# A change to a kernel

A Trainium2 kernel in raw Bass. Each change is traced through the code before it is run; then its result is given, and at the end why.

## The inputs

From the reference program:

~~~python
kernel_name = 'mk_xattn_seq_d2_seqx_r4_08a0d3'
~~~

The reference program's inputs, by name, type and shape:

~~~text
x: float32 [16, 512, 256]
ctx_768: float32 [16, 64, 192]
L0_xattn_Wqkv: float32 [256, 768]
L0_xattn_Wproj_sa: float32 [256, 256]
L0_xattn_bproj_sa: float32 [256]
L0_xattn_g1: float32 [256]
L0_xattn_b1: float32 [256]
L0_xattn_Wq_ca: float32 [256, 256]
L0_xattn_Wkv_ca: float32 [192, 512]
L0_xattn_Wproj_ca: float32 [256, 256]
L0_xattn_bproj_ca: float32 [256]
L0_xattn_g2: float32 [256]
L0_xattn_b2: float32 [256]
L0_xattn_Wff1: float32 [256, 1024]
L0_xattn_bff1: float32 [1024]
L0_xattn_Wff2: float32 [1024, 256]
L0_xattn_bff2: float32 [256]
L0_xattn_g3: float32 [256]
L0_xattn_b3: float32 [256]
L1_xattn_W_proj: float32 [192, 256]
L1_xattn_b_proj: float32 [256]
L1_xattn_g_state: float32 [256]
L1_xattn_beta_state: float32 [256]
L1_xattn_g_input: float32 [256]
L1_xattn_beta_input: float32 [256]
L1_xattn_g_out: float32 [256]
L1_xattn_beta_out: float32 [256]
L1_xattn_W_u: float32 [512, 256]
L1_xattn_b_u: float32 [256]
L1_xattn_W_r: float32 [512, 256]
L1_xattn_b_r: float32 [256]
L1_xattn_W_n: float32 [512, 256]
L1_xattn_b_n: float32 [256]
~~~

## The kernel

This version passes the check below. Parts that the changes do not touch are left out, as marked.

~~~python
import concourse.bass as bass
from concourse import mybir
from contextlib import ExitStack
def build(nc, x, ctx_768, l0_wqkv, l0_wproj_sa, l0_bproj_sa, l0_g1, l0_b1, l0_wq_ca, l0_wkv_ca, l0_wproj_ca,
          l0_bproj_ca, l0_g2, l0_b2, l0_wff1, l0_bff1, l0_wff2, l0_bff2, l0_g3, l0_b3, l1_w_proj, l1_b_proj,
          l1_g_state, l1_beta_state, l1_g_input, l1_beta_input, l1_g_out, l1_beta_out, l1_w_u, l1_b_u, l1_w_r,
          l1_b_r, l1_w_n, l1_b_n, out):
    f32 = mybir.dt.float32
    f32r = mybir.dt.float32r
    bf16 = mybir.dt.bfloat16
    ALU = mybir.AluOpType
    ACT = mybir.ActivationFunctionType
    AX = mybir.AxisListType
    B, T, D = x.shape
    C, DC = ctx_768.shape[1:]
    DFF = l0_wff1.shape[1]
    P = 128
    H = 16
    DH = D // H
    NT = T // P
    NF = D // P
# ... lines 22 to 26 left out
    NP = H // 2
    QW = 32
    EPS = 1e-5
    ATT_SCALE = float(DH) ** -0.5
    ROUTE_SCALE = float(D) ** -0.5
# ... lines 32 to 35 left out
    with es:
        def sb(name, shape, dt=f32):
            return es.enter_context(nc.sbuf_tensor(name, shape, dt))
        def sb_over(name, shape, dt, name2, shape2, dt2):
            with nc.sbuf_tensor(name, shape, dt) as first:
                pass
            return first, sb(name2, shape2, dt2)
# ... lines 43 to 69 left out
            return cols[:, COLS.index(name), f:f + 1]
        ident = sb("ident", [P, P])
        halves_bf = sb("halves_bf", [P, 2, P], bf16)
# ... lines 73 to 78 stand in the diff
        mv_of = sb("mv", [P, len(NORMS), NT, 2])
        ve_of = sb("ve", [P, len(NORMS), NT])
        rstd_of = sb("rstd", [P, len(NORMS), NT])
        xh = sb("xh", [P, NT, D])
        x_ln = xh
        hT_a = sb("hT_a", [P, NF, T])
        hidden_sb = hT_a
        psnT = hT_a
        hT = sb("hT", [P, NF, T])
        h3_parts, weighed_sb = sb_over("h3_parts", [P, 2, NF, T], f32r, "weighed_sb", [P, 2, 2, T], f32)
        h3_hi, h3_lo = h3_parts[:, 0], h3_parts[:, 1]
        parts = sb("parts", [P, 2, NF, T], f32r)
        part_hi, part_lo = parts[:, 0, :, :], parts[:, 1, :, :]
        q_st = sb("q_st", [P, NP, T], f32r)
        k_st = sb("k_st", [P, NP, T], f32r)
        gT_lo, across = sb_over("gT_lo", [P, NFF, T], f32r, "across", [P, NFF, T], f32)
        q2T = across[:, 0:NF, :]
        att2T = across[:, NF:2 * NF, :]
        nm2_ca = gT_lo[:, 2 * NF, :].rearrange("p (t r a h) -> p t r a h", r=4, a=2, h=H)
        nmT_ca = gT_lo[:, 2 * NF + 1, :]
        v_sa = sb("v_sa", [P, NT, (H - 1) * (DH + 1) + QW])
        v_heads = v_sa[:, :, 0:H * (DH + 1)].rearrange("p t (h d) -> p t h d", h=H)
        negm = sb("negm", [P, NT, H])
        negm2 = sb("negm2", [P, NT, H])
# ... lines 103 to 115 left out
        pick = sb("pick", [P, NF, 4, C], f32r)
        v_ca = sb("v_ca", [P, NP, 2 * QW])
        tokT = sb("tokT", [P, NF, C])
        tok = sb("tok", [P, D])
        rmax = sb("rmax", [P, 2 * NT])
        rden = sb("rden", [P, 2 * NT])
        route = turned[:, 0, 0:NT * C].rearrange("p (t c) -> p t c", c=C)
        routeT = turned[:, 0, NT * C:NT * C + 2 * P].rearrange("p (i c) -> p i c", c=P)
        gates = sb("gates", [P, 4, NF, T])
        xT, t_r, t_u, cand = (gates[:, k, :, :] for k in range(4))
        probs2 = gates[:, :, :, :].rearrange("p k f t -> p (k f) t")
        routed = cand.rearrange("p a (b d) -> p (a b) d", d=D)
        y_sb = t_r.rearrange("p a (b d) -> p (a b) d", d=D)
        d_q = nc.dram_tensor("d_q", [2, D, T], f32, kind="Internal").ap()
        d_k = nc.dram_tensor("d_k", [2, D, T], f32, kind="Internal").ap()
        bank = [es.enter_context(nc.psum_tensor(f"bank{k}", [P, 512], f32)) for k in range(3)]
        acc = [es.enter_context(nc.psum_tensor("acc0", [P, 512], f32))]
        wide = [es.enter_context(nc.psum_tensor(f"wide{k}", [P, 2, 512], f32)) for k in range(2)]
        MAX_UNITS = []
# ... lines 135 to 140 stand in the diff
            return [(w[0][0], w[0][1:], int(w[1]) if len(w) > 1 else 0) for w in words]
        NS = NG * NT
        NMAX = len(MAX_UNITS)
        def attend(lo, hi):
            steps = []
            for st in range(lo, hi):
                steps += [("A", "st", st)] if st < NS else []
                steps += [("A", "pv", st - 1)] if st else []
                if st and st % NT == 0:
                    steps += [("A", "norm", st // NT - 1)]
            return steps
        def maxes(lo, hi):
# ... lines 153 to 181 stand in the diff
        PHASES = {name: (j, [x for x in ORDER if x[0] in stages]) for name, (j, stages) in PHASES.items()}
        BEFORE = {"fill0": [], "fill1": ["fill0"], "fill2": ["fill1"], "loop": ["fill2", "loop"],
                  "drain0": ["loop"], "drain1": ["drain0"], "drain2": ["drain1"]}
        PER, S = {}, {}
        def sem(name, per):
            PER[name] = per
            S[name] = es.enter_context(nc.semaphore(name))
        def n(name, b, c):
            j, off = b
            assert off * PER[name] + c > 0, "a wait for nothing"
            return j * PER[name] + (off * PER[name] + c)
# ... lines 193 to 196 left out
        for name, per in [
            ("x_in", 16), ("x_res_in", 16), ("ctx_in", 32),
# ... lines 199 to 205 stand in the diff
            ("max_stacked", 64),
# ... lines 207 to 213 stand in the diff
            ("gelu_done", NFF), ("gelu_hi", NFF), ("gelu_lo", NFF), ("x3_done", NT),
            ("rmax_done", 1), ("rbias_done", 1), ("rexp_done", NT), ("rtotal_done", 1), ("rden_done", 1),
            ("routeT_done", 1), ("routed_done", NT), ("tr_done", NF), ("tu_done", NF), ("rp_done", NF),
# ... lines 217 to 222 left out
        BANK_OF = {
# ... lines 224 to 244 left out
        for g in range(NG):
            BANK_OF["pv2", g] = [(("pv2", g), ("pv2_turned", g + 1))]
        for i in range(2):
            BANK_OF["proj", i] = [(("proj", i), ("x1_done", i + 1))]
            BANK_OF["proj2", i] = [(("proj2", i), ("x2_done", i + 1))]
# ... lines 250 to 255 stand in the diff
            BANK_OF["ff2", t] = [(("ff2", t), ("x3_done", t + 1))]
        BANK_OF["ra", 1] = [(("r", 1), ("tr_done", 2))]
        ACC_OF = {("pv", NT * g): [(("pv", g), ("pv_turned", g + 1))] for g in range(NG)}
        ACC_OF["ra", 0] = [(("r", 0), ("tr_done", 1))]
# ... lines 260 to 266 stand in the diff
        LAST = {}
        FILLS = {}
        for ring, tiles, of in (("bank", bank, BANK_OF), ("acc", acc, ACC_OF), ("wide", wide, WIDE_OF)):
            for phase, (_, steps) in PHASES.items():
# ... lines 271 to 287 left out
        def free(pe, now, b, use):
# ... lines 289 to 292 left out
            else:
                names = []
                for phase in BEFORE[now.phase]:
                    while (phase, ring, k) not in LAST and BEFORE[phase]:
                        phase = BEFORE[phase][0]
# ... lines 298 to 304 left out
        def filled(now, use):
            ring, k, _, _ = PLACE[now.phase, use]
            return S[BY_STEPS[use][0]] if use in BY_STEPS else S[f"{ring}_full{k}"]
        def full(eng, now, use):
            ring, k, _, fills = PLACE[now.phase, use]
            if use in BY_STEPS:
                name, c = BY_STEPS[use]
                eng.wait_ge(S[name], n(name, now.batch("A"), c))
            else:
                j = PHASES[now.phase][0]
                ahead = sum(FILLS.get((phase, ring, k), 0) for phase, (at, _) in PHASES.items()
                            if at < j and phase != "loop")
                name = f"{ring}_full{k}"
                eng.wait_ge(S[name], n(name, (now.j, max(0, min(j, B - 3))), ahead + fills))
            return TILES[ring][k]
# ... lines 320 to 351 left out
        def _(sp):
            loads = {first_in: 0, w_in: 0}
            def load(dst, src, arrived=w_in):
                loads[arrived] += 16
                sp.dma_start(dst, src).then_inc(arrived, 16)
            load(wqkv[:, :, :], l0_wqkv.rearrange("(f p) n -> p f n", p=P), first_in)
            sp.dma_start(x_ln[:, :, :], x_v[0]).then_inc(S["x_in"], 16)
# ... lines 359 to 363 left out
            def load_rest(b, _):
# ... lines 365 to 377 left out
                for dst, w in ((wproj_sa, l0_wproj_sa), (wproj_ca, l0_wproj_ca)):
                    wv = w.rearrange("(q e j d) n -> e j d q n", e=2, j=HG, d=DH)
                    for j in range(HG):
                        for e in range(2):
                            row = j * QW + e * DH
# ... lines 383 to 385 left out
            def load_p(b, _):
                if now.phase == "fill0":
                    return
                if now.phase == "fill1":
                    sp.wait_ge(S["h1"], n("h1", b, 0))
                else:
                    sp.wait_ge(S["h2"], n("h2", now.batch("B"), NF))
                sp.dma_start(x_ln[:, :, :], x_v[b[0] + b[1]]).then_inc(S["x_in"], 16)
            def load_ctx(b, _):
                if now.phase != "fill1":
                    sp.wait_ge(S["ctxT_done"], n("ctxT_done", b, 0))
                for half in range(2):
                    sp.dma_start(ctx_sb[half * C:half * C + C, :], ctx_768[b[0] + b[1]]).then_inc(S["ctx_in"], 16)
            def load_x(b, _):
                if now.phase != "fill1":
                    sp.wait_ge(S["psn_norm"], n("psn_norm", b, 0))
                    sp.wait_ge(S["xT_done"], n("xT_done", b, 0))
                sp.dma_start(xs[:, :, :], x_v[b[0] + b[1]]).then_inc(S["x_res_in"], 16)
            def parts_out(b, name, dram):
                for f in range(NF):
                    for p, part in enumerate(("hi", "lo")):
                        src = (part_hi, part_lo)[p]
# ... lines 408 to 432 stand in the diff
                    row = row_of(part)
                    sp.dma_start(dst[row:row + 1, :, :].bitcast(f32), nmT[part * NP:part * NP + NP, :].bitcast(f32))\
                      .then_inc(S[done], 16)
            run(sp, now, {
# ... lines 437 to 443 stand in the diff
        def _(pool):
            pool.memset(k2_ramp[:], 1.0).then_inc(zeroed, 1)
# ... lines 446 to 448 left out
            pool.memset(neg_half[:, :], -0.5).then_inc(consts, 1)
# ... lines 450 to 469 left out
            pool.affine_select(out=k2_ramp[:, :, :], in_=k2_ramp[:, :, :], compare_op=ALU.is_ge, fill=0.0, base=0,
                               pattern=[[-64, 2], [-DH, 4]], channel_multiplier=1).then_inc(picked, 1)
            pool.wait_ge(picked, 1)
            pool.affine_select(out=k2_ramp[:, :, :], in_=k2_ramp[:, :, :], compare_op=ALU.is_ge, fill=0.0,
                               base=DH - 1, pattern=[[64, 2], [DH, 4]], channel_multiplier=-1).then_inc(picked, 1)
# ... lines 475 to 484 left out
            def root(ln):
                k = NORMS.index(ln)
                def step(b, _):
                    pool.wait_ge(S[f"{ln}_var"], n(f"{ln}_var", b, NT + 1))
                    pool.tensor_tensor(rstd_of[:, k, :], ve_of[:, k, :], neg_half[:, :], ALU.pow)\
                        .then_inc(S[f"{ln}_rstd"], 1)
                return step
            def bias(tile, row, ready, count, done):
                def step(b, _):
                    pool.wait_ge(S[ready], n(ready, b, count))
                    for t in range(NT):
                        last = pool.tensor_tensor(tile[:, t, :], tile[:, t, :], row[:, :], ALU.add)
                    last.then_inc(S[done], 1)
                return step
            def finish(b, _):
# ... lines 500 to 510 left out
                pool.tensor_tensor(mark[:, :], neg_half[:, 0:1], neg_half[:, 0:1], ALU.mult).then_inc(S["y_left"], 1)
# ... lines 512 to 517 left out
        def _(act):
# ... lines 519 to 522 left out
            def turned(use, dst, done, gain, bias):
                def step(b, _):
                    for f in range(NF):
                        ps = full(act, now, (use, f))
                        act.activation(dst[:, f, :], ps[:, :], ACT.Identity, scale=col(gain, f), bias=col(bias, f))\
                           .then_inc(S[done], 1)
# ... lines 529 to 535 left out
            def high(use, before):
                def step(b, _):
                    for f in range(NF):
                        ps = full(act, now, (use, f))
                        ob, own = outs_batch(now, b, use)
                        if ob is not None and f == 0:
                            act.wait_ge(S[f"{before}_lo_done"], n(f"{before}_lo_done", ob, own * NF))
                            act.wait_ge(S[f"{before}_hi_out"], n(f"{before}_hi_out", ob, own * 16 * NF))
                        act.activation(part_hi[:, f, :], ps[:, :], ACT.Copy).then_inc(S[f"{use}_hi_done"], 1)
# ... lines 545 to 551 left out
            def ctx_turned(b, _):
                ps = full(act, now, ("ctxT", 0))
                act.activation(ctxT[:, 0, :], ps[:, 0:P], ACT.Copy)
                act.activation(ctxT[0:CK[1], 1, :], ps[0:CK[1], P:2 * P], ACT.Copy).then_inc(S["ctxT_done"], 1)
            def queries2(b, _):
                for f in range(NF):
                    ps = full(act, now, ("q2", f))
                    act.activation(q2T[:, f, :], ps[:, :], ACT.Copy).then_inc(S["q2_done"], 1)
            def values2(b, _):
                ps = full(act, now, ("v2", 0))
                for e in range(2):
                    rows = slice(e * C, e * C + C)
# ... lines 564 to 571 left out
            def maxima(use, dst, rows, done):
                def step(b, _):
                    ps = full(act, now, (use, 0))
                    act.activation(dst[:, :], ps[0:rows, :], ACT.Copy).then_inc(S[done], 1)
                return step
            def exps(b, st):
# ... lines 578 to 580 left out
                for pr in range(2):
                    ps = full(act, now, ("st", 2 * st + pr))
                    if st >= 2:
                        act.wait_ge(S["pv_used"], n("pv_used", b, st - 1))
                    act.activation(probs[:, st % 2, 2 * pr:2 * pr + 2, kb * P:T], ps[:, :, 0:T - kb * P], ACT.Exp,
                                   scale=ATT_SCALE).then_inc(S["exp_done"], 1)
            def exps2(b, u):
# ... lines 588 to 590 left out
                act.activation(probs2[:, 2 * u:2 * u + 2, :], ps[:, :, :], ACT.Exp,
                               scale=ATT_SCALE).then_inc(S["exp2_done"], 1)
            def gelu(b, f):
                ps = full(act, now, ("ff1", f))
                if f >= 2:
                    act.wait_ge(S["gelu_lo"], n("gelu_lo", b, f - 1))
# ... lines 597 to 602 stand in the diff
                    act.activation(xT[:, f, :], ps[:, :], ACT.Copy).then_inc(S["xT_done"], 1)
            def route_exps(b, _):
                ps = full(act, now, ("route", 0))
                act.wait_ge(S["rbias_done"], n("rbias_done", b, 1))
                for t in range(NT):
                    act.activation(route[:, t, :], ps[:, t * C:t * C + C], ACT.Exp, bias=rmax[:, NT + t:NT + t + 1],
                                   scale=ROUTE_SCALE).then_inc(S["rexp_done"], 1)
            def route_turned(b, _):
# ... lines 611 to 616 stand in the diff
                    act.activation(dst[:, f, :], ps[:, :], ACT.Tanh, scale=0.5, bias=half_bias[:, i, f:f + 1])\
                       .then_inc(S[done], 1)
                return step
            def candidate(b, f):
                ps = full(act, now, ("n", f))
                act.activation(cand[:, f, :], ps[:, :], ACT.Tanh, bias=col("b_n", f)).then_inc(S["cand_done"], 1)
            run(act, now, {
# ... lines 624 to 626 left out
                "ln2T": turned("ln2T", hT, "h2", "g2", "b2"),
                "ln3T": turned_high,
# ... lines 629 to 636 stand in the diff
        def _(dve):
            dve.memset(k_st[:, :, :].bitcast(f32), 1.0).then_inc(consts_dve, 1)
            dve.wait_ge(zeroed, N_ZERO)
            dve.memset(v_heads[:, :, :, DH:DH + 1], 1.0).then_inc(consts_dve, 1)
            dve.memset(v_ca[0:C, :, DH:DH + 1], 1.0).then_inc(consts_dve, 1)
            dve.memset(v_ca[C:2 * C, :, QW + DH:QW + DH + 1], 1.0).then_inc(consts_dve, 1)
# ... lines 643 to 654 left out
            def stat(ln, src, ready=None):
                k = NORMS.index(ln)
                stats, mv, ve = stats_of[:, k], mv_of[:, k], ve_of[:, k]
                def step(b, _):
# ... lines 659 to 670 left out
            def norm(ln, src, dst):
                k = NORMS.index(ln)
                mv, rstd = mv_of[:, k], rstd_of[:, k]
                def step(b, _):
                    dve.wait_ge(S[f"{ln}_rstd"], n(f"{ln}_rstd", b, 1))
                    for t in range(NT):
                        dve.tensor_scalar(dst[:, t, :], src(t), mv[:, t, 0:1], rstd[:, t:t + 1], ALU.subtract,
                                          ALU.mult)\
                           .then_inc(S[f"{ln}_norm"], 1)
                return step
            def low(use, outs):
                def step(b, _):
                    for f in range(NF):
                        dve.wait_ge(S[f"{use}_hi_done"], n(f"{use}_hi_done", b, f + 1))
                        ps = full(dve, now, (use, f))
                        ob, own = outs_batch(now, b, use)
                        if ob is not None and f == 0:
                            dve.wait_ge(S[outs], n(outs, ob, own * 16 * NF))
                        dve.tensor_tensor(part_lo[:, f, :], ps[:, :], part_hi[:, f, :].bitcast(f32), ALU.subtract)\
                           .then_inc(S[f"{use}_lo_done"], 1)
                return step
            def keys2(b, _):
                ps = full(dve, now, ("k2", 0))
                keys = ps[:, 0:NF * C].rearrange("p (f c) -> p f c", f=NF).unsqueeze(2).to_broadcast([P, NF, 4, C])
                rows = k2_rows[:, :].unsqueeze(1).unsqueeze(3).to_broadcast([P, NF, 4, C])
                dve.tensor_tensor(k2_diag[:, :, :, :], keys, rows, ALU.mult).then_inc(S["k2_done"], 1)
            def tokens(b, _):
                ps = full(dve, now, ("tok", 0))
                dve.tensor_tensor(tok[:, :], ps[:, 0:D], btok_row[:, :], ALU.add).then_inc(S["tok_done"], 1)
            def maximum(b, u):
                qb, h, per = MAX_UNITS[u]
                w = (qb + 1) * P
                ps = full(dve, now, ("max", u))
                dve.tensor_reduce(negm[:, qb, h:h + 2 * per].rearrange("p (m e) -> p e m", e=2),
# ... lines 705 to 714 stand in the diff
                    dve.tensor_copy(parts(0), src).then_inc(S[hi_done], 1)
                    dve.wait_ge(S[hi_done], n(hi_done, b, 1))
                    dve.tensor_tensor(parts(1), src, parts(0).bitcast(f32), ALU.subtract).then_inc(S[lo_done], 1)
                return step
            def normalise(use, turned, packed, att, names):
                blocked, inverted, divided, done = names
                blocks = turned.rearrange("p (t r) -> p t r", r=QW)
                pairs = packed.rearrange("p (t e r) -> p e t r", e=2, r=DH)
                def step(b, g):
# ... lines 724 to 728 left out
                    dve.reciprocal(inv[:, :], blocks[:, :, DH]).then_inc(S[inverted], 1)
# ... lines 730 to 739 left out
            def residual(use, src, biased, done):
                def step(b, i):
                    if i == 0:
                        dve.wait_ge(S[biased], n(biased, b, 1))
                    ps = full(dve, now, (use, i))
                    dve.tensor_tensor(xs[:, 2 * i:2 * i + 2, :], ps[:, :].rearrange("p (t d) -> p t d", t=2),
                                      src[:, 2 * i:2 * i + 2, :], ALU.add).then_inc(S[done], 1)
# ... lines 747 to 752 left out
            def route_max(b, _):
                ps = full(dve, now, ("route", 0))
                dve.tensor_reduce(rmax[:, 0:NT], ps[:, 0:NT * C].rearrange("p (t c) -> p t c", t=NT), AX.X, ALU.max,
                                  negate=True).then_inc(S["rmax_done"], 1)
                dve.wait_ge(S["rmax_done"], n("rmax_done", b, 1))
                dve.tensor_scalar(rmax[:, NT:2 * NT], rmax[:, 0:NT], ROUTE_SCALE, None, ALU.mult)\
                   .then_inc(S["rbias_done"], 1)
            def route_sum(b, _):
                dve.wait_ge(S["rexp_done"], n("rexp_done", b, NT))
# ... lines 762 to 774 stand in the diff
                                         op0=ALU.add, op1=ALU.mult).then_inc(S["rp_done"], 1)
            def update(b, f):
                dve.wait_ge(S["cand_done"], n("cand_done", b, f + 1))
                dve.tensor_tensor(cand[:, f, :], cand[:, f, :], xT[:, f, :], ALU.subtract)\
                   .then_inc(S["diff_done"], 1)
                dve.wait_ge(S["diff_done"], n("diff_done", b, f + 1))
                dve.scalar_tensor_tensor(out=t_u[:, f, :], in0=t_u[:, f, :], scalar=1.0, in1=cand[:, f, :],
                                         op0=ALU.add, op1=ALU.mult).then_inc(S["step_done"], 1)
                dve.wait_ge(S["step_done"], n("step_done", b, f + 1))
                dve.scalar_tensor_tensor(out=cand[:, f, :], in0=t_u[:, f, :], scalar=0.5, in1=xT[:, f, :],
                                         op0=ALU.mult, op1=ALU.add).then_inc(S["new_done"], 1)
            def prepare(b, _):
# ... lines 787 to 789 left out
                dve.tensor_scalar(w_n[:, 0:NF, :], w_n[:, 0:NF, :], 0.5, None, ALU.mult).then_inc(prepared, 1)
                for w, (hi, lo) in enumerate(((wff1_hi, wff1_lo), (wff2_hi, wff2_lo))):
                    hi, lo = (part[:, :, :].rearrange("p f n -> p (f n)") for part in (hi, lo))
                    dve.tensor_copy(hi, ff_f32[:, w]).then_inc(prepared, 1)
                    dve.wait_ge(prepared, 2 * w + 2)
                    dve.tensor_tensor(lo, ff_f32[:, w], hi.bitcast(f32), ALU.subtract).then_inc(prepared, 1)
# ... lines 796 to 806 left out
            run(dve, now, {
# ... lines 808 to 810 left out
                "psn_stat": stat("psn", of(xs), ("x3_done", NT)), "psn_norm": norm("psn", of(xs), xh),
                "inn_stat": stat("inn", of(routed), ("routed_done", NT)), "inn_norm": norm("inn", of(routed), xh),
# ... lines 813 to 823 stand in the diff
                "norm2": normalise("pv2", turned[:, 1, :], packed[:, 1, :], att2T,
                                   ("pv2_turned", "sum2_inv", "pv2_divided", "att2_done")),
# ... lines 826 to 832 stand in the diff
            pe.wait_ge(first_in, N_FIRST)
            pe.wait_ge(consts, N_CONST)
# ... lines 835 to 838 left out
            def turn(use, src, ready):
                def step(b, _):
                    for f in range(NF):
                        ps = free(pe, now, b, (use, f))
                        for t in range(NT):
                            if f == 0:
                                pe.wait_ge(S[ready], n(ready, b, t + 1))
                            last = pe.transpose(ps[:, t * P:t * P + P], src[:, t, f * P:f * P + P], ident[:, :])
                        last.then_inc(filled(now, (use, f)), 1)
                return step
            def project_T(use, w, at, rhs, ready):
                def step(b, _):
                    for f in range(NF):
                        ps = free(pe, now, b, (use, f))
                        for kt in range(NF):
                            pe.wait_ge(S[ready], n(ready, b, kt + 1))
                            last = pe.matmul(ps[:, :], w[:, kt, at + f * P:at + f * P + P], rhs[:, kt, :],
                                             start=(kt == 0), stop=(kt == NF - 1))
                        last.then_inc(filled(now, (use, f)), 1)
                return step
            def values(b, i):
# ... lines 860 to 864 left out
                last.then_inc(filled(now, ("v", i)), 1)
            def ctx_turn(b, _):
# ... lines 867 to 870 left out
                last.then_inc(filled(now, ("ctxT", 0)), 1)
            def ctx_features(use, w):
                def step(b, _):
                    ps = free(pe, now, b, (use, 0))
                    pe.wait_ge(S["ctxT_done"], n("ctxT_done", b, 1))
                    for f in range(NF):
                        for c in range(NC):
                            last = pe.matmul(ps[:, f * C:f * C + C], w[0:CK[c], c, f * P:f * P + P],
                                             ctxT[0:CK[c], c, 0:C], start=(c == 0), stop=(c == NC - 1))
                    last.then_inc(filled(now, (use, 0)), 1)
                return step
            def ctx_rows(use, w, at):
                def step(b, _):
                    ps = free(pe, now, b, (use, 0))
                    for c in range(NC):
                        last = pe.matmul(ps[:, 0:D], ctxT[0:CK[c], c, :], w[0:CK[c], c, at:at + D],
                                         start=(c == 0), stop=(c == NC - 1))
# ... lines 888 to 896 stand in the diff
                for i in range(2 * per):
                    e, m, at = i % 2, (h0 + i) // 2, (i // 2) * w
                    pe.matmul(ps[:, e, at:at + w], q_st[64 * e:64 * e + SA_K, m, qb * P:qb * P + P],
                              k_st[64 * e:64 * e + SA_K, m, 0:w], start=(i < 2), stop=False)
                for s in range(2):
                    for e in range(2):
                        rows = slice(64 * e, 64 * e + 64)
                        diagonal = ps[:, e, 0:per * w].rearrange("p (h w) -> p h w", w=w)[:, :, qb * P + 64 * s:w]
                        last = pe.matmul(diagonal, halves_bf[rows, s, :],
                                         mask_bf[rows, s, 64 * s:P].unsqueeze(1).to_broadcast([64, per, P - 64 * s]),
                                         start=False, stop=(s == 1))
                last.then_inc(filled(now, ("max", u)), 1)
            def scores2(b, t):
# ... lines 910 to 922 stand in the diff
                    pe.wait_ge(S[ready], n(ready, b, 1))
                    for t in range(NT):
                        last = pe.transpose(ps[0:rows, t * P:t * P + P], src(t).bitcast(f32), ident[:, :])
                    last.then_inc(filled(now, (use, 0)), 1)
                return step
            def scores_T(b, st):
                g, kb = st // NT, st % NT
                if st == 0:
                    pe.wait_ge(S["max_stacked"], n("max_stacked", b, 64))
                for pr in range(2):
# ... lines 933 to 938 left out
                    for s in range(2):
                        for i in range(2):
                            rows, cols_s = slice(64 * i, 64 * i + 64), slice(64 * s, 64 * s + 64)
                            last = pe.matmul(ps[:, i, cols_s], mask_bf[rows, s, :], halves_bf[rows, s, cols_s],
                                             start=False, stop=(s == 1))
                    last.then_inc(filled(now, ("st", u)), 1)
            def weigh(b, st):
# ... lines 946 to 949 left out
                pe.wait_ge(S["exp_done"], n("exp_done", b, 2 * st + 2))
# ... lines 951 to 954 left out
            def scores2_T(b, u):
                if u == 0:
                    pe.wait_ge(S["nmT2_done"], n("nmT2_done", b, 1))
                ps = free(pe, now, b, ("st2", u))
                f, pair = u // 2, slice(2 * (u % 2), 2 * (u % 2) + 2)
                for g in range(2):
                    rows = slice(64 * g, 64 * g + 64)
                    pe.matmul(ps[:, g, :], k2_diag[rows, f, pair, :].rearrange("p i c -> p (i c)"), q2T[rows, f, :],
                              start=True, stop=False)
                for g in range(2):
                    rows = slice(64 * g, 64 * g + 64)
                    last = pe.matmul(ps[:, g, :], pick[rows, f, pair, :].rearrange("p i c -> p (i c)"),
                                     nmT_ca[rows, :], start=False, stop=True)
                last.then_inc(filled(now, ("st2", u)), 1)
            def weigh2(b, g):
# ... lines 970 to 977 left out
                last.then_inc(filled(now, ("pv2", g)), 1)
            def project_out(use, w, src, done):
                def step(b, i):
                    ps = free(pe, now, b, (use, i))
                    for t in (2 * i, 2 * i + 1):
                        for q in range(NG // 2):
                            if t == 0:
                                pe.wait_ge(S[done], n(done, b, q + 1))
                            last = pe.matmul(ps[:, (t % 2) * D:(t % 2) * D + D], src[:, q, t * P:t * P + P],
                                             w[:, q, :], start=(q == 0), stop=(q == NG // 2 - 1))
                    last.then_inc(filled(now, (use, i)), 1)
                return step
            def hidden(b, f):
# ... lines 991 to 1004 left out
                last.then_inc(filled(now, ("ff1", f)), 1)
            def hidden_out(b, t):
# ... lines 1007 to 1017 left out
                last.then_inc(filled(now, ("ff2", t)), 1)
# ... lines 1019 to 1022 left out
            def route_scores(b, _):
# ... lines 1024 to 1030 left out
                last.then_inc(filled(now, ("route", 0)), 1)
            def route_turn(b, _):
# ... lines 1033 to 1037 left out
                last.then_inc(filled(now, ("routeT", 0)), 1)
            def route_tokens(b, _):
                pe.wait_ge(S["routeT_done"], n("routeT_done", b, 1))
                pe.wait_ge(S["tok_done"], n("tok_done", b, 1))
                for i in range(2):
                    ps = free(pe, now, b, ("routed", i))
                    rows = slice(i * C, i * C + C)
# ... lines 1045 to 1047 left out
                    last.then_inc(filled(now, ("routed", i)), 1)
            def gate(use, w, first, first_ready, kts, starts=True, ends=True):
                def step(b, f):
                    ring, k, _, _ = PLACE[now.phase, (use, f)]
                    ps = free(pe, now, b, (use, f)) if starts else TILES[ring][k]
                    for kt in kts:
                        rhs, ready, c = ((first, first_ready, kt + 1) if kt < NF else (hT, "inn_done", kt - NF + 1))
                        if f == 0:
                            pe.wait_ge(S[ready], n(ready, b, c))
                        last = pe.matmul(ps[:, :], w[:, kt, f * P:f * P + P], rhs[:, kt % NF, :],
                                         start=(starts and kt == kts[0]), stop=(ends and kt == kts[-1]))
                    if ends:
                        last.then_inc(filled(now, (use, f)), 1)
                return step
            def new_turn(b, _):
                for i in range(2):
# ... lines 1064 to 1066 left out
                    for t in (2 * i, 2 * i + 1):
                        for f in range(NF):
                            at = (t % 2) * D + f * P
                            last = pe.transpose(ps[:, at:at + P], cand[:, f, t * P:t * P + P], ident[:, :])
                    last.then_inc(filled(now, ("new", i)), 1)
# ... lines 1072 to 1113 left out
~~~

## The check

Each version is built for the chip and then run in the instruction-level simulator with its race detector on. The run must end, and the outputs must be finite and agree with the reference within bounds. A version can fail by a data race, a semaphore race, a deadlock, NaN or inf, wrong values, a read of memory that it has not written, or a refusal by the build. The simulator fills memory that was never written with NaN and refuses most reads of bytes that still belong to an earlier tile.

## Change 1, to the kernel above

~~~diff
--- before.py
+++ after.py
@@ -73,6 +73,7 @@
         mask_bf = sb("mask_bf", [P, 2, P], bf16)
         neg_half = sb("neg_half", [P, NT])
         mark = sb("mark", [P, 1])
+        table_mark = sb("table_mark", [P, 1])
         xs = sb("xs", [P, NT, D])
         NORMS = ("ln1", "ln2", "ln3", "psn", "inn", "fin")
         stats_of = sb("stats", [P, len(NORMS), NT, 6])
@@ -135,6 +136,7 @@
         for qb in range(NT):
             per = T // ((qb + 1) * P)
             MAX_UNITS += [(qb, h, per) for h in range(0, H, 2 * per)]
+        MAX_UNITS = [u for half in range(2) for u in MAX_UNITS if u[1] // (H // 2) == half]
         ST_UNITS = [(g, kb, pr) for g in range(NG) for kb in range(NT) for pr in range(2)]
         def steps_of(text):
             words = [w.split(".") for w in text.split()]
@@ -153,29 +155,31 @@
             return [("P", "max", u) for u in range(lo, hi)]
         ORDER = (
             steps_of("Bproj.0 Bproj.1 Bln2_stat") + attend(0, 1) + steps_of("Fnew Ffin_stat") + attend(1, 2)
-            + steps_of("Bln2_norm Ffin_norm") + attend(2, 3) + steps_of("BctxT") + attend(3, 4)
-            + steps_of("Bln2T Pload_p Bk2 Bq2 Bv2 Aload_ctx") + attend(4, 5) + steps_of("Bmax2.0 Bmax2.1")
-            + attend(5, 6) + steps_of("Bmax2.2 Bmax2.3 Pln1_stat") + attend(6, 7) + steps_of("Pln1_norm")
-            + attend(7, 8) + steps_of("Bnegm2 Pln1T") + attend(8, 9) + steps_of("Pq Bst2.0 Bst2.1")
-            + attend(9, 10) + steps_of("Bpv2.0 Bpv2.1 Bst2.2 Bst2.3 Bnorm2.0") + attend(10, 11)
-            + steps_of("Bpv2.2 Bnorm2.1 Bpv2.3") + attend(11, 12) + steps_of("Bnorm2.2 Bnorm2.3")
-            + attend(12, 13) + steps_of("Pk") + attend(13, 14) + steps_of("Bproj2.0 Bproj2.1 Bln3_stat")
-            + attend(14, 17) + steps_of("Pstack Pload_rest BtokT Bln3_norm Pv.0 Btok Bln3T Pv.1 Bff1.0"))
+            + steps_of("Bln2_norm BctxT") + attend(2, 4) + steps_of("Ffin_norm")
+            + steps_of("Bln2T Pload_p Bk2 Bq2 Bv2 Aload_ctx") + attend(4, 5) + steps_of("Bmax2.0")
+            + attend(5, 6) + steps_of("Bmax2.1") + attend(6, 7) + steps_of("Bmax2.2")
+            + attend(7, 8) + steps_of("Bmax2.3 Bsplit2 Pln1_stat") + attend(8, 9) + steps_of("Bnegm2 Pln1_norm")
+            + attend(9, 10) + steps_of("Bst2.0 Bst2.1 Pln1T Pq Bpv2.0 Bpv2.1 Bst2.2 Bst2.3") + attend(10, 11) + steps_of("Bnorm2.0 Bnorm2.1")
+            + attend(11, 12) + steps_of("Bpv2.2 Bnorm2.2 Bpv2.3 Bnorm2.3")
+            + attend(12, 13) + steps_of("Pk Pstack0 BtokT") + attend(13, 14) + steps_of("Bproj2.0 Bproj2.1 Bln3_stat") + attend(14, 15) + steps_of("Bln3_norm")
+            + attend(15, 17) + steps_of("Pstack1 Pload_rest Btable_gelu Pv.0 Bln3T Pv.1 Bff1.0"))
         at = 0
         for f in range(1, NFF):
-            hi = at + (f >= 5)
+            hi = at + 1
             ORDER += steps_of(f"Bff1.{f}") + maxes(at, hi)
             at = hi
+        ORDER += steps_of("Btable_exp")
         for t in range(NT):
-            ORDER += steps_of(f"Bff2.{t}") + maxes(at, at + 1)
-            at += 1
-        for text, more in (("Bpsn_stat BxT", 2), ("Broute", 2), ("Bpsn_norm", 1), ("BpsnT", 1), ("BrouteT", 1),
-                           ("Brouted Bra.0 Binn_stat", 1), ("Bra.1 Binn_norm", 1), ("BinnT Aload_x", 1), ("Brb.0", 1),
-                           ("Brb.1", 1), ("Bu.0", 1), ("Bu.1", 1)):
+            hi = at + 1 + (t < NT - 1)
+            ORDER += steps_of(f"Bff2.{t}") + maxes(at, hi)
+            at = hi
+        for text, more in (("BxT Bpsn_stat", 1), ("Broute", 2), ("Bpsn_norm Btok BrouteT", 0), ("BpsnT", 1),
+                           ("Brouted Bra.0 Binn_stat", 1), ("Bra.1 Binn_norm", 1), ("BinnT Aload_x", 0), ("Brb.0", 1),
+                           ("Brb.1", 1), ("Bu.0", 2), ("Psplit Bu.1 Pnegm", 0)):
             hi = min(at + more, NMAX)
             ORDER += steps_of(text) + maxes(at, hi)
             at = hi
-        ORDER += maxes(at, NMAX) + steps_of("Psplit_max Bn.0 Pnegm Bn.1 Abias_a Pprepare")
+        ORDER += steps_of("Bn.0 Bn.1 Abias_a Pprepare")
         AHEAD = {"P": 3, "A": 2, "B": 1, "F": 0}
         PHASES = {"fill0": (-3, "P"), "fill1": (-2, "AP"), "fill2": (-1, "BAP"), "loop": (0, "FBAP"),
                   "drain0": (B - 3, "FBA"), "drain1": (B - 2, "FB"), "drain2": (B - 1, "F")}
@@ -199,7 +203,7 @@
             ("h1", NF), ("h2", NF), ("h3", NF), ("psn_done", NF), ("inn_done", NF), ("xT_done", NF),
             ("q_hi_done", NF), ("k_hi_done", NF), ("q_lo_done", NF), ("k_lo_done", NF),
             ("q_hi_out", 16 * NF), ("q_lo_out", 16 * NF), ("k_hi_out", 16 * NF), ("k_lo_out", 16 * NF),
-            ("q_stacked", 16 * 6), ("k_stacked", 16 * 6),
+            ("q_stacked0", 16 * 6), ("k_stacked0", 16 * 6), ("q_stacked1", 16 * 6), ("k_stacked1", 16 * 6),
             ("v_done", 2), ("ctxT_done", 1), ("k2_done", 1), ("v2_done", 2),
             ("tokT_done", NF), ("tok_done", 1),
             ("max_done", len(MAX_UNITS)), ("nm_hi_done", 1), ("nm_lo_done", 1), ("nmT_done", 1),
@@ -207,7 +211,7 @@
             ("exp_done", len(ST_UNITS)), ("pv_used", NG * NT),
             ("pv_turned", NG), ("sum_inv", NG), ("pv_divided", NG), ("att_done", NG // 2), ("x1_done", 2),
             ("q2_done", NF),
-            ("max2_done", NT), ("nm2_hi_done", 1), ("nm2_lo_done", 1), ("nmT2_done", 1),
+            ("max2_done", 2 * NT), ("nm2_hi_done", 1), ("nm2_lo_done", 1), ("nmT2_done", 1),
             ("exp2_done", NP // 2), ("pv2_turned", NG), ("sum2_inv", NG), ("pv2_divided", NG),
             ("att2_done", NG // 2), ("x2_done", 2),
             ("x_biased", 1), ("x1b_done", 1), ("x2b_done", 1), ("h3_hi_done", NF), ("h3_lo_done", NF),
@@ -250,6 +254,8 @@
             BANK_OF["u", i] = [(("u", i), ("tu_done", i + 1))]
             BANK_OF["n", i] = [(("n", i), ("cand_done", i + 1))]
             BANK_OF["v", i] = [(("v", i), ("v_done", i + 1))]
+        for t in range(NT):
+            BANK_OF["max2", t] = [(("max2", 2 * t + g), ("max2_done", 2 * t + g + 1)) for g in range(2)]
         for f in range(NFF):
             BANK_OF["ff1", f] = [(("ff1", f), ("gelu_hi", f + 1))]
         for t in range(NT):
@@ -260,7 +266,6 @@
         WIDE_OF = {("max", u): [(("max", u), ("max_done", u + 1))] for u in range(len(MAX_UNITS))}
         WIDE_OF.update({("st", st): [(("st", u), ("exp_done", u + 1)) for u in (2 * st, 2 * st + 1)]
                         for st in range(NS)})
-        WIDE_OF.update({("max2", t): [(("max2", t), ("max2_done", t + 1))] for t in range(NT)})
         WIDE_OF.update({("st2", u): [(("st2", u), ("exp2_done", u + 1))] for u in range(NP // 2)})
         BY_STEPS = {("pv", g): ("pv_used", NT * (g + 1)) for g in range(NG)}
         PLACE = {}
@@ -408,25 +413,27 @@
                         sp.wait_ge(S[f"{name}_{part}_done"], n(f"{name}_{part}_done", b, f + 1))
                         sp.dma_start(dram[p, f * P:f * P + P, :], src[:, f, :].bitcast(f32))\
                           .then_inc(S[f"{name}_{part}_out"], 16)
-            def stack(b, name, dram, slots, dst, base_odd):
+            def stack(b, name, half, dram, slots, dst):
+                pairs = slice(half * NP // 2, half * NP // 2 + NP // 2)
                 for p in range(2):
                     out_sem = f"{name}_{('hi', 'lo')[p]}_out"
-                    if name != "q":
-                        sp.wait_ge(S[out_sem], n(out_sem, b, 16 * NF))
+                    sp.wait_ge(S[out_sem], n(out_sem, b, 16 * NF))
                     src = dram[p].rearrange("(m e d) t -> e d m t", e=2, d=DH)
                     for slot in range(3):
                         if slots[slot] == p:
                             for e in range(2):
-                                row = e * base_odd + slot
-                                sp.dma_start(dst[row:row + 3 * DH - slot:3, :, :].bitcast(f32), src[e])\
-                                  .then_inc(S[f"{name}_stacked"], 16)
+                                row = e * P // 2 + slot
+                                sp.dma_start(dst[row:row + 3 * DH - slot:3, pairs, :].bitcast(f32), src[e][:, pairs])\
+                                  .then_inc(S[f"{name}_stacked{half}"], 16)
             Q_SLOTS = (0, 0, 1)
             K_SLOTS = (1, 0, 0)
-            def stack_a(b, _):
-                if now.phase != "fill0":
-                    sp.wait_ge(S["exp_done"], n("exp_done", b, 0))
-                stack(b, "q", d_q, Q_SLOTS, q_st, P // 2)
-                stack(b, "k", d_k, K_SLOTS, k_st, P // 2)
+            def stack_half(half):
+                def step(b, _):
+                    if now.phase != "fill0":
+                        sp.wait_ge(S["exp_done"], n("exp_done", b, (half - 1) * len(ST_UNITS) // 2))
+                    stack(b, "q", half, d_q, Q_SLOTS, q_st)
+                    stack(b, "k", half, d_k, K_SLOTS, k_st)
+                return step
             def maxima(b, ready, done, dst, row_of):
                 sp.wait_ge(S[ready], n(ready, b, 1))
                 for part in range(4):
@@ -437,7 +444,7 @@
                 "load_p": load_p, "load_ctx": load_ctx, "load_x": load_x, "load_rest": load_rest,
                 "q": lambda b, _: parts_out(b, "q", d_q),
                 "k": lambda b, _: parts_out(b, "k", d_k),
-                "stack": stack_a,
+                "stack0": stack_half(0), "stack1": stack_half(1),
                 "negm": lambda b, _: maxima(b, "nmT_done", "max_stacked", q_st, lambda p: p // 2 * 64 + SA_K + p % 2),
             })
         @block.gpsimd
@@ -597,6 +604,10 @@
                 act.activation(hidden_sb[:, f % 2, :], ps[:, :], ACT.Gelu, bias=bff1[:, f:f + 1])\
                    .then_inc(S["gelu_done"], 1)
                 act.activation(gT_hi[:, f, :], ps[:, :], ACT.Gelu, bias=bff1[:, f:f + 1]).then_inc(S["gelu_hi"], 1)
+            def table(function):
+                def step(b, _):
+                    act.activation(table_mark[:, :], neg_half[:, 0:1], function)
+                return step
             def state_turned(b, _):
                 for f in range(NF):
                     ps = full(act, now, ("xT", f))
@@ -611,6 +622,13 @@
                 ps = full(act, now, ("routeT", 0))
                 act.activation(routeT, ps[:, 0:2 * P].rearrange("p (i c) -> p i c", i=2), ACT.Copy)\
                    .then_inc(S["routeT_done"], 1)
+            def routed_norm(b, _):
+                act.wait_ge(S["rden_done"], n("rden_done", b, 1))
+                for i in range(2):
+                    ps = full(act, now, ("routed", i))
+                    for t in (i, i + 2):
+                        act.activation(routed[:, t, :], ps[:, (t // 2) * D:(t // 2) * D + D], ACT.Copy,
+                                       scale=rden[:, NT + t:NT + t + 1]).then_inc(S["routed_done"], 1)
             def gate(i, use, dst, done):
                 def step(b, f):
                     ps = full(act, now, (use, f))
@@ -629,8 +647,8 @@
                 "psnT": turned("psnT", psnT, "psn_done", "g_state", "beta_state"),
                 "innT": turned("innT", hT, "inn_done", "g_input", "beta_input"),
                 "negm": maxima("negmT", nmT, 2 * H, "nmT_done"), "negm2": maxima("negm2T", nmT_ca, P, "nmT2_done"),
-                "st": exps, "st2": exps2,
-                "ff1": gelu, "xT": state_turned, "route": route_exps, "routeT": route_turned,
+                "st": exps, "st2": exps2, "table_exp": table(ACT.Exp), "table_gelu": table(ACT.Gelu),
+                "ff1": gelu, "xT": state_turned, "route": route_exps, "routeT": route_turned, "routed": routed_norm,
                 "rb": gate(0, "r", t_r, "tr_done"), "u": gate(1, "u", t_u, "tu_done"), "n": candidate,
             })
         @block.vector
@@ -705,10 +723,11 @@
                                   ps[:, :, 0:per * w].rearrange("p a (h w) -> p a h w", w=w), AX.X, ALU.max,
                                   negate=True).then_inc(S["max_done"], 1)
             def maximum2(b, t):
-                ps = full(dve, now, ("max2", t))
-                dve.tensor_reduce(negm2[:, t, :].rearrange("p (a h) -> p a h", a=2),
-                                  ps[:, :, :].rearrange("p a (h c) -> p a h c", c=C), AX.X, ALU.max,
-                                  negate=True).then_inc(S["max2_done"], 1)
+                for g in range(2):
+                    ps = full(dve, now, ("max2", 2 * t + g))
+                    dve.tensor_reduce(negm2[:, t, g * H // 2:(g + 1) * H // 2],
+                                      ps[:, :].rearrange("p (h c) -> p h c", c=C), AX.X, ALU.max,
+                                      negate=True).then_inc(S["max2_done"], 1)
             def split_max(src, parts, ready, count, hi_done, lo_done):
                 def step(b, _):
                     dve.wait_ge(S[ready], n(ready, b, count))
@@ -762,13 +781,6 @@
                 dve.tensor_reduce(rden[:, 0:NT], route, AX.X, ALU.add).then_inc(S["rtotal_done"], 1)
                 dve.wait_ge(S["rtotal_done"], n("rtotal_done", b, 1))
                 dve.reciprocal(rden[:, NT:2 * NT], rden[:, 0:NT]).then_inc(S["rden_done"], 1)
-            def routed_norm(b, _):
-                dve.wait_ge(S["rden_done"], n("rden_done", b, 1))
-                for i in range(2):
-                    ps = full(dve, now, ("routed", i))
-                    for t in (i, i + 2):
-                        dve.tensor_scalar(routed[:, t, :], ps[:, (t // 2) * D:(t // 2) * D + D],
-                                          rden[:, NT + t:NT + t + 1], None, ALU.mult).then_inc(S["routed_done"], 1)
             def reset(b, f):
                 dve.wait_ge(S["tr_done"], n("tr_done", b, f + 1))
                 dve.scalar_tensor_tensor(out=t_r[:, f, :], in0=t_r[:, f, :], scalar=1.0, in1=psnT[:, f, :],
@@ -813,11 +825,11 @@
                 "fin_stat": stat("fin", new_state), "fin_norm": norm("fin", new_state, y_sb),
                 "q": low("q", "k_lo_out"), "k": low("k", "q_lo_out"),
                 "k2": keys2, "tok": tokens, "max": maximum, "max2": maximum2,
-                "split_max": split_max(negm[:, :, :].rearrange("p t (m e) -> p t e m", e=2),
+                "split": split_max(negm[:, :, :].rearrange("p t (m e) -> p t e m", e=2),
                                        lambda a: nm2[:, :, :, :].rearrange("p t a (b m) -> p t a b m", b=2)[:, :, :, a, :],
                                        "max_done", len(MAX_UNITS), "nm_hi_done", "nm_lo_done"),
-                "negm2": split_max(negm2[:, :, :].unsqueeze(2).to_broadcast([P, NT, 4, H]),
-                                   lambda a: nm2_ca[:, :, :, a, :], "max2_done", NT, "nm2_hi_done",
+                "split2": split_max(negm2[:, :, :].unsqueeze(2).to_broadcast([P, NT, 4, H]),
+                                   lambda a: nm2_ca[:, :, :, a, :], "max2_done", 2 * NT, "nm2_hi_done",
                                    "nm2_lo_done"),
                 "norm": normalise("pv", turned[:, 0, :], packed[:, 0, :], attT,
                                   ("pv_turned", "sum_inv", "pv_divided", "att_done")),
@@ -826,7 +838,7 @@
                 "proj": residual("proj", xs, "x_biased", "x1_done"),
                 "prepare": prepare, "ln3T": h3_low, "ff1": hidden_low,
                 "proj2": residual("proj2", xs, "x1b_done", "x2_done"), "ff2": hidden_residual,
-                "route": route_max, "routeT": route_sum, "routed": routed_norm, "rb": reset, "n": update,
+                "route": route_max, "routeT": route_sum, "rb": reset, "n": update,
             })
         @block.tensor
         def _(pe):
@@ -888,9 +900,10 @@
                     last.then_inc(filled(now, (use, 0)), 1)
                 return step
             def scores(b, u):
-                if u == 0:
-                    pe.wait_ge(S["q_stacked"], n("q_stacked", b, PER["q_stacked"]))
-                    pe.wait_ge(S["k_stacked"], n("k_stacked", b, PER["k_stacked"]))
+                if u % (len(MAX_UNITS) // 2) == 0:
+                    for name in ("q_stacked", "k_stacked"):
+                        name += str(2 * u // len(MAX_UNITS))
+                        pe.wait_ge(S[name], n(name, b, PER[name]))
                 qb, h0, per = MAX_UNITS[u]
                 w = (qb + 1) * P
                 ps = free(pe, now, b, ("max", u))
@@ -910,13 +923,14 @@
                 if t == 0:
                     pe.wait_ge(S["q2_done"], n("q2_done", b, NF))
                     pe.wait_ge(S["k2_done"], n("k2_done", b, 1))
-                ps = free(pe, now, b, ("max2", t))
+                ps = [free(pe, now, b, ("max2", 2 * t + g)) for g in range(2)]
                 for f in range(NF):
                     for g in range(2):
                         rows = slice(64 * g, 64 * g + 64)
-                        last = pe.matmul(ps[:, g, f * 4 * C:f * 4 * C + 4 * C], q2T[rows, f, t * P:t * P + P],
+                        last = pe.matmul(ps[g][:, f * 4 * C:f * 4 * C + 4 * C], q2T[rows, f, t * P:t * P + P],
                                          k2_diag[rows, f, :, :].rearrange("p i c -> p (i c)"), start=True, stop=True)
-                last.then_inc(filled(now, ("max2", t)), 1)
+                        if f == NF - 1:
+                            last.then_inc(filled(now, ("max2", 2 * t + g)), 1)
             def turn_max(use, src, rows, ready):
                 def step(b, _):
                     ps = free(pe, now, b, (use, 0))
~~~

### Trace

1. The diff in order.
 - `table_mark` [P,1] is added in SBUF.
 - `MAX_UNITS` is sorted by head half.
 - `ORDER` is rearranged: `Ffin_norm` is later, `Bln3_norm` and `BtokT` are earlier, `Btok` is later, the stack is split, and the max units are redistributed.
 - `q_stacked`/`k_stacked` become two semaphores each; `max2_done` doubles.
 - `max2` leaves the wide ring for the bank ring.
 - `stack` works on half the pairs, behind an `exp_done` wait.
 - `table` steps appear on ACT; `routed_norm` moves from DVE to ACT.
 - `maximum2` and `scores2` work per g; DVE steps are renamed `split`/`split2`; `scores` waits per half.

2. Sizes. The views give T=512, D=256, NT=4, NF=2, H=16, DH=16, NP=8 and NG=4. `gT_lo[:, 2 * NF + 1, :]` needs NFF of at least 6, so NFF=8 fits. `len(ST_UNITS)`=32.

3. Max units. qb=0 has per=4 and h=0,8; qb=1 has four units; qb=2 and qb=3 have eight each: 22. Each half gets 11 and no unit straddles head 8. Does `ORDER` still issue all 22 without the final `maxes(at, NMAX)`? ff1.1 to ff1.7 give 7; ff2 gives 2+2+2+1, reaching 14; then 1, 2, 0, 1, 1, 1, 0, 1, 1 reach 22, and `Bu.0` is clipped. `Psplit` follows with 22 issued. Complete.

4. Stack semaphores. `Q_SLOTS` (0,0,1) gives slots 0 and 1 for p=0 and slot 2 for p=1, two values of e each: 6 DMAs, 96. `scores` waits at u=0 for name "0" and at u=11 for 22//22=1. For half 0 the wait is `n("exp_done", b, -16)`; in fill1 batch 1 that is 16, so the assertion holds. Sixteen exps are steps st=0..7, groups 0 and 1. The lines mapping group to pair are left out; `MAX_UNITS` pairs are `(h0 + i) // 2`, and four heads a group make groups 0 and 1 pairs 0..3. The next batch's writes of `d_q` follow PE's q matmuls, which follow the max units that waited on both halves. Closed.

5. `max2` in banks. `scores2` takes two banks; column blocks f*256 fill 512. The increment comes at f=1 for each g. `maximum2` reduces [P,8,64] into `negm2[:, t, 8g:8g+8]`, the earlier head order. `split2` waits for 8, the new `2 * NT`. DVE frees each bank in order, and three banks hold two at a time, so no cycle shows.

6. `routed_norm` on ACT reads PSUM and writes `cand` in SBUF with a per-partition scale. The Trainium skill's ScalarE page lets an ACTIVATE take a [128,1] scale pointer, and `rden` is waited for by `rden_done`. Does DVE rewrite `rden` too soon? The next `route_sum` waits on a later `rexp_done` from ACT, behind these reads. `probs2` slot 3 shares `cand`; its PE readers precede the routed matmul. Closed.

7. `table` reads `neg_half`, filled by Pool under `consts`. ACT's startup waits are left out. `table_mark` has no reader. The steps add no semaphore.

8. `Ffin_norm` later. It reads PSUM `new` after attend(2,4). Between them the bank ring gives only `ctxT`, which by count follows proj.0, proj.1, new.0, new.1 and takes proj.1's bank. `Bln2T` comes after the norm in order. No cycle.

9. `Btok` later. It reads `ctxT`, which ACT rewrites only after the next PE transposes, behind this matmul. `route_tokens` waits on `tok_done`. Closed.

10. `Bln3_norm` earlier: `xh`. PE's `Pln1T` read `xh` before; `ln3_rstd` descends from `x2_done`, hence from proj2 on PE, which follows `Pln1T`. So `xh` is ordered.

11. `Bln3_norm` earlier: the overlay `h3_parts, weighed_sb = sb_over(...)`. `weighed_sb` [P,2,2,T] f32 shares every byte with `h3_parts`. The attention `turned` and `packed`, used as `turned[:, 0, :]` and `packed[:, 0, :]`, have the shape of its two halves; the defining line is left out, but the fit is close (two [P,2,T] f32 buffers, with `route` living in `turned` only after ff1). Then `turned[:, 0, :]` is `h3_hi[:, 0, :]` byte for byte. What orders ACT's `ln3T` write of `h3_hi` after the last attention norm?

12. Before the change, attend(14,17) contains st=16, hence `("A","norm",3)`, and `Bln3_norm` came after it on the DVE queue. PE's `ln3T` waits for `ln3_norm`, so ACT's write followed all of norm 3. Now the order is attend(14,15), `Bln3_norm`, then attend(15,17), with norm 3 inside it. `ln3_norm` increments no longer imply norm 3.

13. Other chains to `ln3T`: PE issues pv 15, Pv.0, ln3T. PE waits for `exp_done`, which does not involve norm 3. Bank order is proj2.0, proj2.1, v.0, ln3T.0, so ln3T.0 needs `x2_done` 1, already satisfied before norm 3. `Pv.0` reuses an older bank. `Btable_gelu` waits for nothing. `pv_turned` 4 frees acc only for later users; `att_done` is waited for by proj in the next iteration. No printed wait joins norm 3 to ACT's `ln3T`; lines 529 to 535, `turned_high`, are left out.

14. DVE, reading acc after pv 15 and working through `turned`, `sum_inv`, `packed` and `att`, can thus overlap ACT writing `h3_hi`. `h3_low` on DVE stays behind norm 3 in its queue.

15. Weighing. The counts, stack split, bank move and ACT move close. The removed queue order between norm 3 and ln3T leaves two engines on overlaid bytes with no visible semaphore, on every loop pass. The forecast is a data race, tempered by the unseen alias line and `turned_high`.

Verdict before the run: it fails with a data race (chance of passing: 36 in 100).

### Result

The version failed with a data race.

~~~text
RaceCondition: Single-core race (core 0)
WRITE(h3_parts) without proper synchronization with prior op WRITE(weighed_sb) which is DVE instruction #191, but this WRITE is only synchronized with DVE instructions through #190.
Prior Instruction I-5733 : DVE StreamTranspose wait:S[pv_used]>=32 out=[dt.float32@weighed_sb_set:[[2048, 128], [1, 512]]] in=[dt.float32@acc0_set:[[512, 128], [1, 512]]]  update:S[pv_turned]++1
Current Instruction I-2116 : ACT Activation out=[dt.float32r@h3_parts_set:[[2048, 128], [1, 512]]] in=[dt.float32@bank2_set:[[512, 128], [1, 512]], dt.float32@cols_set+10:[[28, 128], [1, 1]], dt.float32@cols_set+8:[[28, 128], [1, 1]], 0] func=ActivationFunctionType.Identity  update:S[h3_hi_done]++1
~~~

## Trying a fix

Step 12 found it: DVE #191, the StreamTranspose waiting for `pv_used` 32, belongs to norm 3 of fill2; ACT's `h3_hi` write is synchronized only through #190. `ln3T` needs its own wait for the A batch's second `att_done`, which keeps `Bln3_norm` early.

~~~diff
--- before.py
+++ after.py
@@ -557,4 +557,8 @@
                                           ps[:, t * D:t * D + D].rearrange("p (h d) -> p h d", h=H), ACT.Copy)
                 last.then_inc(S["v_done"], 1)
+            def h3_turned(b, i):
+                if now.phase != "drain1":
+                    act.wait_ge(S["att_done"], n("att_done", now.batch("A"), NG // 2))
+                turned_high(b, i)
             def ctx_turned(b, _):
                 ps = full(act, now, ("ctxT", 0))
@@ -644,5 +648,5 @@
                 "v": values, "ctxT": ctx_turned, "v2": values2, "tokT": tokens_turned,
                 "ln2T": turned("ln2T", hT, "h2", "g2", "b2"),
-                "ln3T": turned_high,
+                "ln3T": h3_turned,
                 "psnT": turned("psnT", psnT, "psn_done", "g_state", "beta_state"),
                 "innT": turned("innT", hT, "inn_done", "g_input", "beta_input"),
~~~

The wait puts ACT behind norm 3, and `h3_hi_done` carries that order to DVE's low part. Norm 3 needs only exps earlier in ACT's order, so no cycle appears. In drain1 no A stage runs, and `proj` already waits for the last `att_done`. The remaining risks are the unseen increment of `att_done`, the unseen `now.batch`, and a second fault from the many other moves that this race hid. Chance of passing: 74 in 100.

The patched version passed the check.

The run confirms that waiting for `att_done` clears the report and that no second fault followed; the patched version was not run on a chip. It cures the fault and keeps `Bln3_norm` early. It gives up the overlap of ACT's `ln3T` with norm 3. That `proj` waits for `att_done` in `drain1` rests on a left-out line. Putting `Bln3_norm` back behind `attend(15, 17)` in the printed `ORDER` would restore the queue order instead, but it would undo that move (not run).

## Why change 1 failed

The rule: accesses of two engines to the same bytes, at least one of them a write, need a synchronization chain; the message names two writes. Before the change, DVE's queue and the `ln3_norm` wait on PE supplied it.

A run on a chip could give wrong values: the Trainium skill's overview says unsynchronized concurrent access by engines to the same memory is a real hazard. The transposed rows or `h3_hi` could be overwritten (not run).

The trace in hindsight. Steps 11 to 13 decided it, and they hold. In step 6 "slot 3" is the slot of `gates`, which is rows 6 and 7 of `probs2`. Step 11's identity of `turned` with `weighed_sb` rested on a left-out line; the message's DVE transpose into `weighed_sb` settles it. Step 13 left `turned_high` open; the message settles that nothing there orders the pair. Step 2's NFF=8 was inferred. Step 9 assumed that `tok` is computed from `ctxT`, in left-out lines; the patched version keeps that order and passes.

To carry over. When a step moves ahead of another on one engine's queue, find each buffer, overlaid or not, whose reuse by another engine depended on that queue order through a later semaphore, and check that some wait still covers the step left behind.
